# A change to a kernel

A Trainium2 kernel in raw Bass. Each change is traced through the code before it is run; then its result is given, and at the end why.

## The inputs

From the reference program:

~~~python
kernel_name = 'mk_adj_resnorm_d4_adj_512_6e130a'
~~~

The reference program's inputs, by name, type and shape:

~~~text
x: float32 [128, 64, 512]
adj: int32 [64, 64]
L0_gnn_W: float32 [512, 1024]
L0_gnn_b: float32 [512]
L1_gnn_W_heads: float32 [4, 512, 512]
L1_gnn_a_heads: float32 [4, 1024]
L1_gnn_W_out: float32 [2048, 512]
L1_gnn_a_out: float32 [1024]
L1_gnn_w1: float32 [512, 512]
L1_gnn_b1: float32 [512]
L1_gnn_w2: float32 [512, 512]
L1_gnn_b2: float32 [512]
L1_gnn_ln_gamma: float32 [512]
L1_gnn_ln_beta: float32 [512]
L2_gnn_W: float32 [512, 512]
L2_gnn_a_src: float32 [512]
L2_gnn_a_dst: float32 [512]
L3_gnn_W: float32 [512, 512]
L3_gnn_a_src: float32 [512]
L3_gnn_a_dst: float32 [512]
~~~

## The kernel

This version passes the check below. Parts that the changes do not touch are left out, as marked.

~~~python
from contextlib import ExitStack
import concourse.bass as bass
from concourse import mybir
F32 = mybir.dt.float32
F32R = mybir.dt.float32r
I32 = mybir.dt.int32
ALU = mybir.AluOpType
ACT = mybir.ActivationFunctionType
AX_X = mybir.AxisListType.X
P = 128
D = 512
KC = D // P
NODES = 64
HEADS = 4
# ... lines 15 to 22 left out
def capped(n, most):
    return min(n, most) if isinstance(n, int) else n
def split_passes(hi_lhs, lo_lhs, hi_rhs, lo_rhs):
    return ((hi_lhs, hi_rhs), (hi_lhs, lo_rhs), (lo_lhs, hi_rhs))
def product(nc, out, lhs, rhs, chunks, first=True, last=True):
    n = len(chunks)
    for c, (kl, kr) in enumerate(chunks):
        passes = split_passes(lhs[0][:, kl, :], lhs[1][:, kl, :], rhs[0][:, kr, :], rhs[1][:, kr, :])
        for q, (a, b) in enumerate(passes):
            ins = nc.tensor.matmul(out, a, b, start=first and c == 0 and q == 0,
                                   stop=last and c == n - 1 and q == 2)
    return ins
class Attention:
    def __init__(self, nc, mem, ctx, name, heads, slope, scores_psum, turned_psum, mask=None, f_parts=1):
# ... lines 37 to 57 left out
        self.summed, self.leaky, self.masked = sem("summed"), sem("leaky"), sem("masked")
        self.peaked, self.exp_ready, self.inverted = sem("peaked"), sem("exp_ready"), sem("inverted")
        self.prob_ready, self.turned_done, self.turned_ready = (
            sem("prob_ready"), sem("turned_done"), sem("turned_ready"))
    def pool_zero(self, nc):
        nc.gpsimd.memset(self.turned[:], 0.0).then_inc(self.zeroed, 1)
    def pool_diag(self, nc, pool, t, i64):
        pool.wait_ge(self.f_ready, self.f_parts * t + (self.f_parts + 1) // 2)
        ge(pool, self.scores_done, t)
        shape = [P, self.heads, NODES]
        nc.gpsimd.tensor_tensor(self.diag[:], i64[:, None, :].to_broadcast(shape),
                                self.f[:, 0:self.heads, None].to_broadcast(shape),
                                ALU.mult).then_inc(self.diag_ready, 1)
    def pe_scores(self, nc, pe, t, same_graph):
        pe.wait_ge(self.diag_ready, t + 1)
        ge(pe, self.summed, t)
        nc.tensor.matmul(self.scores_psum, same_graph[:], self.diag[:].rearrange("p h j -> p (h j)"),
                         start=True, stop=True).then_inc(self.scores_done, 1)
    def dve_before_exp(self, nc, dve, t, fill):
# ... lines 77 to 80 left out
        nc.vector.tensor_tensor(self.e1[:], self.scores_psum.rearrange("p (h j) -> p h j", h=self.heads),
                                self.f[:, self.heads:, None].to_broadcast(shape), ALU.add
                                ).then_inc(self.summed, 1)
        dve.wait_ge(self.summed, t + 1)
# ... lines 85 to 93 left out
    def act_exp(self, nc, act, t):
        ge(act, self.prob_ready, t)
        act.wait_ge(self.peaked, t + 1)
        ge(act, self.inverted, t)
        nc.scalar.activation(self.ex[:, 0, :], self.e2[:, 0, :], ACT.Exp, bias=self.peak[:],
                             accum_out=self.total[:]).then_inc(self.exp_ready, 1)
    def dve_after_exp(self, nc, dve, t):
        dve.wait_ge(self.exp_ready, t + 1)
        ge(dve, self.prob_ready, t)
        nc.vector.reciprocal(self.inv[:], self.total[:]).then_inc(self.inverted, 1)
    def pool_prob(self, nc, pool, t):
        pool.wait_ge(self.inverted, t + 1)
        pool.wait_ge(self.exp_ready, t + 1)
        ge(pool, self.turned_done, t)
        for g in range(2):
            ins = nc.gpsimd.tensor_tensor(self.prob[:, :, g, :], self.ex[:],
                                          self.inv[:, :, None].to_broadcast([P, self.heads, NODES]), ALU.mult)
        ins.then_inc(self.prob_ready, 1)
    def pe_turn(self, nc, pe, t, ident):
        pe.wait_ge(self.prob_ready, t + 1)
        ge(pe, self.turned_ready, 2 * t)
        for h in range(self.heads):
            ins = nc.tensor.transpose(self.turned_psum[:, h, :],
                                      self.prob[:, h, :, :].rearrange("p g j -> p (g j)"), ident[:])
        ins.then_inc(self.turned_done, 1)
    def act_turned(self, nc, act, t):
        act.wait_ge(self.turned_done, t + 1)
        if isinstance(t, int) and t == 0:
            act.wait_ge(self.zeroed, 1)
        for g in range(2):
            r = slice(g * NODES, (g + 1) * NODES)
            nc.scalar.copy(self.turned[r, :, r], self.turned_psum[r, :, r]).then_inc(self.turned_ready, 1)
class HeadAttention:
    def __init__(self, nc, mem, ctx, name, kept, diag, ones, mask):
# ... lines 128 to 146 left out
        self.summed, self.leaky, self.masked = sem("summed"), sem("leaky"), sem("masked")
        self.peaked, self.shifted, self.exp_ready = sem("peaked"), sem("shifted"), sem("exp_ready")
        self.totalled, self.inverted, self.prob_ready = sem("totalled"), sem("inverted"), sem("prob_ready")
        self.turned_done, self.turned_ready = sem("turned_done"), sem("turned_ready")
    def pool_diag(self, nc, pool, t, p, j, i64):
        pool.wait_ge(self.f_ready[j], 8 * p + HEADS)
        ge(pool, self.scores_done, t)
        hi, lo = self.f_halves[:, 0:HEADS], self.f_halves[:, HEADS:2 * HEADS]
        nc.gpsimd.tensor_tensor(hi, self.f[:, j, 0:HEADS], self.ones[:, 0:HEADS], ALU.mult
                                ).then_inc(self.f_hi_made, 1)
        pool.wait_ge(self.f_hi_made, t + 1)
        nc.gpsimd.tensor_tensor(lo, self.f[:, j, 0:HEADS], hi.bitcast(F32), ALU.subtract
                                ).then_inc(self.f_lo_made, 1)
        pool.wait_ge(self.f_lo_made, t + 1)
        shape = [P, 2 * HEADS, NODES]
        nc.gpsimd.tensor_tensor(self.diag, i64[:, None, :].to_broadcast(shape),
                                self.f_halves[:, :, None].bitcast(F32).to_broadcast(shape),
                                ALU.mult).then_inc(self.diag_ready, 1)
    def pe_scores(self, nc, pe, t, same_graph):
        pe.wait_ge(self.diag_ready, t + 1)
        ge(pe, self.summed, t)
        for half in range(2):
            ins = nc.tensor.matmul(self.scores_psum, same_graph[:].bitcast(F32R),
                                   self.diag[:, half * HEADS:(half + 1) * HEADS, :].rearrange("p h j -> p (h j)"),
                                   start=half == 0, stop=half == 1)
        ins.then_inc(self.scores_done, 1)
    def dve_before_exp(self, nc, dve, t, p, j, fill):
        self.dve_add(nc, dve, t, p, j)
        self.dve_peak(nc, dve, t, fill)
    def dve_add(self, nc, dve, t, p, j):
# ... lines 177 to 179 left out
        nc.vector.tensor_tensor(self.e1, self.scores_psum.rearrange("p (h j) -> p h j", h=HEADS),
                                self.f[:, j, HEADS:, None].to_broadcast(self.shape), ALU.add
                                ).then_inc(self.summed, 1)
    def dve_peak(self, nc, dve, t, fill):
        dve.wait_ge(self.summed, t + 1)
# ... lines 185 to 195 left out
    def act_exp(self, nc, act, t):
        act.wait_ge(self.shifted, t + 1)
        ge(act, self.prob_ready, t)
        ge(act, self.totalled, t)
        nc.scalar.activation(self.ex, self.e1, ACT.Exp).then_inc(self.exp_ready, 1)
    def dve_after_exp(self, nc, dve, t):
        dve.wait_ge(self.exp_ready, t + 1)
        nc.vector.reduce_sum(self.total[:], self.ex, AX_X).then_inc(self.totalled, 1)
        dve.wait_ge(self.totalled, t + 1)
        ge(dve, self.prob_ready, t)
        nc.vector.reciprocal(self.inv[:], self.total[:]).then_inc(self.inverted, 1)
    def pool_prob(self, nc, pool, t):
        pool.wait_ge(self.inverted, t + 1)
        ge(pool, self.turned_done, t)
        for g in range(2):
            ins = nc.gpsimd.tensor_tensor(self.prob[:, :, g, :], self.ex,
                                          self.inv[:, :, None].to_broadcast(self.shape), ALU.mult)
        ins.then_inc(self.prob_ready, 1)
    def pe_turn(self, nc, pe, t, ident):
        pe.wait_ge(self.prob_ready, t + 1)
        ge(pe, self.turned_ready, 2 * t)
        for h in range(HEADS):
            ins = nc.tensor.transpose(self.turned_psum[:, h, :],
                                      self.prob[:, h, :, :].rearrange("p g j -> p (g j)"), ident[:])
        ins.then_inc(self.turned_done, 1)
    def act_turned(self, nc, act, t, p, j, agg_done):
        act.wait_ge(self.turned_done, t + 1)
        ge(act, agg_done, 4 * (p - 1) + 2 + j + 1)
        for g in range(2):
            r = slice(g * NODES, (g + 1) * NODES)
            nc.scalar.copy(self.turned[r, j, :, :], self.turned_psum[r, :, r]).then_inc(self.turned_ready, 1)
# ... lines 227 to 266 left out
class SlotAttention:
    def __init__(self, nc, ctx, name, slot, cols, scores_psum, turned_psum):
# ... lines 269 to 278 left out
        self.scores_done, self.summed, self.leaky = sem("scores_done"), sem("summed"), sem("leaky")
        self.peaked, self.exp_ready, self.inverted = sem("peaked"), sem("exp_ready"), sem("inverted")
        self.gated, self.prob_ready = sem("gated"), sem("prob_ready")
        self.turned_done, self.turned_ready = sem("turned_done"), sem("turned_ready")
    def pool_zero(self, nc):
        nc.gpsimd.memset(self.turned, 0.0).then_inc(self.zeroed, 1)
    def act_exp(self, nc, act, t):
        ge(act, self.prob_ready, t)
        act.wait_ge(self.peaked, t + 1)
        ge(act, self.inverted, t)
        nc.scalar.activation(self.ex[:, 0, :], self.e2[:, 0, :], ACT.Exp, bias=self.peak,
                             accum_out=self.total).then_inc(self.exp_ready, 1)
    def pe_turn(self, nc, pe, t, ident):
        pe.wait_ge(self.prob_ready, t + 1)
        ge(pe, self.turned_ready, 2 * t)
        nc.tensor.transpose(self.turned_psum[:, 0, :], self.prob[:, 0, :, :].rearrange("p g j -> p (g j)"),
                            ident[:]).then_inc(self.turned_done, 1)
    def act_turned(self, nc, act, t):
        act.wait_ge(self.turned_done, t + 1)
        if isinstance(t, int) and t == 0:
            act.wait_ge(self.zeroed, 1)
        for g in range(2):
            r = slice(g * NODES, (g + 1) * NODES)
            nc.scalar.copy(self.turned[r, :, r], self.turned_psum[r, :, r]).then_inc(self.turned_ready, 1)
# ... lines 303 to 335 left out
def gnn_stack_kernel(nc, x, x_turned, adj, W0T, b0, Wh, ah, Wo, ao, w1, b1, w2, b2, gamma, beta,
                     W2, a2s, a2d, W3, a3s, a3d, out):
    B, N, _ = x.shape
    T = B * N // P
# ... lines 340 to 350 left out
    with ExitStack() as top:
# ... lines 352 to 357 left out
        ident = sb("ident", [P, P])
# ... lines 359 to 361 left out
        same_graph = sb("same_graph", [P, P])
        i64 = sb("i64", [P, NODES])
        norm_consts = sb("norm_consts", [P, 3])
        fill1 = sb("fill1", [P, 1])
# ... lines 366 to 375 left out
        NV = 2 * HEADS
        TR = 2
        kept = w_first[:, TR:KC, :].rearrange("p a (b h n) -> p (a b) h n", b=2, h=HEADS)
        at = HeadAttention(nc, top, top, "ah", kept, diag_halves, ones, mask1)
# ... lines 380 to 387 left out
        with ExitStack() as ctx:
# ... lines 389 to 394 left out
            WP = 2
# ... lines 396 to 417 left out
            junk = ctx.enter_context(nc.psum_tensor("junk0", [P, D], F32))
            early_turn = ctx.enter_context(nc.psum_tensor("early_turn", [P, KC, P], F32))
            early_scores = ctx.enter_context(nc.psum_tensor("early_scores", [P, D], F32))
            early_f = early_turn[:, 0, 0:NV]
# ... lines 422 to 515 left out
            def _(pool):
                nc.gpsimd.memset(ident[:], 0.0).then_inc(zeros_set, 1)
                nc.gpsimd.memset(i64[:], 0.0).then_inc(zeros_set, 1)
                nc.gpsimd.memset(adj_bd, 0.0).then_inc(zeros_set, 1)
                nc.gpsimd.memset(same_graph[:], 0.0).then_inc(zeros_set, 1)
                for k, value in enumerate((LN_EPS, -0.5, -1.0)):
                    nc.gpsimd.memset(norm_consts[:, k:k + 1], value).then_inc(consts_set, 1)
                nc.gpsimd.memset(fill1[:], MASKED_L1).then_inc(consts_set, 1)
                nc.gpsimd.memset(ones[:], 1.0).then_inc(consts_set, 1)
                pool.wait_ge(zeros_set, 4)
                for g in range(2):
                    r = slice(g * NODES, (g + 1) * NODES)
                    pool.wait_ge(zeros_set, 4 + g)
                    nc.gpsimd.memset(same_graph[r, r], 1.0).then_inc(consts_set, 1)
                    pool.wait_ge(consts_set, 6 + g)
                    nc.gpsimd.affine_select(out=i64[:], in_=i64[:], compare_op=ALU.not_equal, fill=1.0,
# ... lines 532 to 534 left out
                nc.gpsimd.affine_select(out=ident[:], in_=ident[:], compare_op=ALU.not_equal, fill=1.0,
# ... lines 536 to 554 left out
                def early(t):
                    if t == 52:
                        at.pool_diag(nc, pool, 0, 0, 0, i64)
                    if t == 54:
                        at.pool_diag(nc, pool, 1, 0, 1, i64)
                    if t == 56:
                        pool.wait_ge(v_part, DOTS)
                        pool.wait_ge(v_rows_stored, 16)
                        at.pool_prob(nc, pool, 0)
                    if t == 59:
                        at.pool_prob(nc, pool, 1)
# ... lines 566 to 591 left out
            def _(act):
                for k in range(2 * KC // WP):
                    first = (k * WP + KC) % (2 * KC)
# ... lines 595 to 598 left out
                    nc.scalar.copy(w0[0][:, first:first + WP, :], w0f[k]).then_inc(w0_hi_ready, 1)
# ... lines 600 to 633 left out
                for t in range(T - 16, T):
# ... lines 635 to 640 left out
                    if t == 55:
                        at.act_exp(nc, act, 0)
                    if t == 58:
                        at.act_turned(nc, act, 0, 0, 0, None)
                        at.act_exp(nc, act, 1)
                    if t == 61:
                        at.act_turned(nc, act, 1, 0, 1, None)
                normalise(T - 1, 1)
            @block.vector
            def _(dve):
# ... lines 651 to 672 left out
                for k in range(2 * KC // WP):
                    first = (k * WP + KC) % (2 * KC)
                    dve.wait_ge(w0_hi_ready, k + 1)
                    nc.vector.tensor_tensor(w0[1][:, first:first + WP, :], w0f[k],
                                            w0[0][:, first:first + WP, :].bitcast(F32),
# ... lines 678 to 683 left out
                def keep_f(i):
# ... lines 685 to 687 left out
                    ge(dve, at.summed, i - 1)
# ... lines 689 to 692 left out
                def early(t):
                    if t in (51, 53, 55, 58):
                        keep_f((51, 53, 55, 58).index(t))
                    if t == 54:
                        at.dve_before_exp(nc, dve, 0, 0, 0, fill1)
                    if t == 56:
                        at.dve_after_exp(nc, dve, 0)
                    if t == 57:
                        at.dve_before_exp(nc, dve, 1, 0, 1, fill1)
                    if t == 59:
                        at.dve_after_exp(nc, dve, 1)
# ... lines 704 to 741 left out
            def _(pe):
                def products(t, r):
# ... lines 744 to 747 left out
                    for part in range(2):
# ... lines 749 to 751 left out
                        ins = product(nc, wj_psum[:], xT[b], w0, chunks, first=part == 0, last=part == 1)
                    ins.then_inc(wj_done, 1)
                    ge(pe, own_ready, t - 1)
                    for part in range(2):
# ... lines 756 to 758 left out
                        ins = product(nc, wi_psum[b][:], xT[b], w0, chunks, first=part == 0, last=part == 1)
# ... lines 760 to 766 left out
                nc.tensor.transpose(nb_psum[1][:, 0:P], adj_bd, ident[:]).then_inc(bd_turned, 1)
# ... lines 768 to 773 left out
                def turn_rows():
                    pe.wait_ge(v_kept, HEADS + 2)
                    for k in range(2):
                        ins = nc.tensor.matmul(v_turned[:, k, :], v_cols[:, :, k], ident[:], start=True, stop=True)
                    ins.then_inc(v_turned_done, 1)
                def turn_early(i):
# ... lines 780 to 782 left out
                    if i > 0:
                        pe.wait_ge(at.f_ready[(i - 1) % 2], NV * ((i - 1) // 2 + 1))
                    for c in range(KC):
                        ins = nc.tensor.transpose(early_turn[:, c, :], early_x[:, c * P:(c + 1) * P], ident[:])
# ... lines 787 to 794 left out
                for t in range(T - 16, T):
# ... lines 796 to 801 left out
                    if t == 54:
                        at.pe_scores(nc, pe, 0, same_graph)
                    if t == 56:
                        at.pe_scores(nc, pe, 1, same_graph)
                    if t == 58:
                        at.pe_turn(nc, pe, 0, ident)
                    if t == 61:
                        at.pe_turn(nc, pe, 1, ident)
                    products(t, t % UN)
        with ExitStack() as ctx:
# ... lines 812 to 834 left out
            v_row = sb("v_row", [P, NV, D])
# ... lines 836 to 852 left out
            agg_done, y_hi_ready, y_lo_ready = sem("agg_done"), sem("y_hi_ready"), sem("y_lo_ready")
# ... lines 854 to 856 left out
            wo_done, who_ready, fo_part, uo_done, exo_ready, nego_ready, att_ready = (
                sem("wo_done"), sem("who_ready"), sem("fo_part"), sem("uo_done"), sem("exo_ready"),
                sem("nego_ready"), sem("att_ready"))
# ... lines 860 to 898 left out
            class Gat:
                def __init__(self, name, q, agg, small, sums, own, at, rows, terms, aggS, z):
# ... lines 901 to 905 left out
                    self.agg_done, self.agg_hi_ready, self.agg_lo_ready = (
# ... lines 907 to 925 left out
            def run(eng, step, first=-2):
                for p in range(first, 2):
# ... lines 928 to 932 left out
            def pair(p):
                return not isinstance(p, int) or 0 <= p < PAIRS
            def fresh(p):
                return not isinstance(p, int) or 0 < p < PAIRS
# ... lines 937 to 958 left out
            def halves(i, r):
                first = 2 * (r % 2)
                return first, slice(first, first + 2), (r // 2) % 2
            @block.sync
            def _(sp):
# ... lines 964 to 976 left out
                def load_dots(t):
                    sp.wait_ge(terms_ready, NV * (t - EARLY))
                    sp.dma_start(xd[:], rows(x1_rows, t)).then_inc(xd_loaded, 16)
                def load_agg(p, j):
                    sp.wait_ge(agg_done, 4 * p + 3 + j)
# ... lines 982 to 997 left out
                def step(p):
                    if fresh(p + 2) and later(p):
# ... lines 1000 to 1006 left out
                    if fresh(p + 2):
# ... lines 1008 to 1013 left out
                run(sp, step, first=0)
# ... lines 1015 to 1024 left out
                def load_rows(g, k):
                    first = (HEADS + k - 2) * D
                    for s in range(2):
                        sp.dma_start(g.v_row[:, s, :], v_rows[s, first:first + D].partition_broadcast(P)
# ... lines 1029 to 1066 left out
                sp.wait_ge(agg_done, 4 * PAIRS)
                sp.dma_start(gamma_row[:], gamma.partition_broadcast(P)).then_inc(rows_loaded, 16)
                sp.wait_ge(terms_ready, NV * (T - EARLY))
# ... lines 1070 to 1088 left out
            def _(pool):
                nc.gpsimd.sem_clear(layer0_sems)
                ao_.pool_zero(nc)
                def products_of(t, p, j, ks):
                    for k in ks:
                        if isinstance(t, int) and t == EARLY and k == 0:
                            pool.wait_ge(v_row_loaded, 32)
                        if k == ks[0]:
                            pool.wait_ge(xd_loaded, 16 * (t - EARLY + 1))
                        if k >= TR:
                            ge(pool, at.f_ready[j], NV * p + k - TR + 1)
                        elif not isinstance(t, int) or t > EARLY:
                            ge(pool, at.f_ready[1 - j], NV * (p - 1 + j) + NV + k - TR + 1)
                        nc.gpsimd.tensor_tensor(terms[:, k % TR, :], xd[:], v_row[:, k, :], ALU.mult
                                                ).then_inc(terms_ready, 1)
# ... lines 1104 to 1114 left out
                def step(p):
                    m = p - 1
                    first = 2 * p + 4, p + 2, 0
                    second = 2 * p + 5, p + 2, 1
                    if pair(p + 1):
                        at.pool_diag(nc, pool, 2 * p + 3, p + 1, 1, i64)
                    if fresh(p + 2):
                        products_of(*first, range(0, 1))
                    if pair(p - 2):
                        split_att(2 * (p - 2) + 1, 1)
                    if fresh(p + 2):
                        products_of(*first, range(1, 2))
                    if pair(p + 1):
                        at.pool_prob(nc, pool, 2 * p + 2)
                    if fresh(p + 2):
                        products_of(*first, range(2, 4))
# ... lines 1131 to 1157 stand in the diff
                    if isinstance(t, int) and t == 0:
                        pool.wait_ge(g.v_loaded, 32)
                    pool.wait_ge(ready, t + 1)
                    ge(pool, g.att.f_ready, 2 * t + k - 1)
                    nc.gpsimd.tensor_tensor(g.terms[:, k, :], x, g.v_row[:, k, :], ALU.mult
                                            ).then_inc(g.terms_ready, 1)
                def diag3(g, t):
                    pool.wait_ge(g.att.f_ready, 2 * t + 1)
                    ge(pool, g.att.scores_done, t)
                    nc.gpsimd.tensor_tensor(g.att.diag[:, 0, :], i64[:],
                                            g.att.f[:, 0:1].to_broadcast([P, NODES]), ALU.mult
                                            ).then_inc(g.att.diag_ready, 1)
                def shift_x1(n, r):
                    pool.wait_ge(x1_loaded[r % 2], loads(n, r))
                    ge(pool, z1_ready, n)
# ... lines 1173 to 1201 left out
                ao_.pool_diag(nc, pool, 2 * m, i64)
                ao_.pool_prob(nc, pool, 2 * m)
                ao_.pool_diag(nc, pool, 2 * m + 1, i64)
                pool.wait_ge(rows_loaded, 32)
                shift_x1(0, 0)
                ao_.pool_prob(nc, pool, 2 * m + 1)
# ... lines 1208 to 1217 left out
            def _(act):
                def dots(t, p, j, ks):
                    for k in ks:
                        if k == 0:
                            ge(act, at.diag_ready, t - 1)
                        if k == HEADS:
                            ge(act, at.summed, t - 1)
                        act.wait_ge(terms_ready, NV * (t - EARLY) + k + 1)
                        nc.scalar.activation(terms[:, k % TR, :], terms[:, k % TR, :], ACT.Identity,
                                             accum_out=at.f[:, j, k:k + 1]).then_inc(at.f_ready[j], 1)
                def y_hi(p, q, n):
                    j, side = EVICTED[n]
                    act.wait_ge(agg_done, 4 * p + 2 * q + j + 1)
# ... lines 1231 to 1237 left out
                def exp(k, half):
                    act.wait_ge(h_done, 2 * k + half + 1)
                    ge(act, hT_lo_ready, 2 * (k - 1) + half + 1)
                    nc.scalar.activation(ex[half][:], hp[half][:], ACT.Exp).then_inc(ex_ready, 1)
                def h_hi(k, half):
                    act.wait_ge(hv_ready, 2 * k + half + 1)
                    ge(act, wo_done, 2 * (k - 1) + half + 1)
                    nc.scalar.copy(hT[0][:, 2 * half:2 * half + 2, :].rearrange("p c n -> p (c n)"), ex[half][:]
                                   ).then_inc(hT_hi_ready, 1)
# ... lines 1247 to 1252 left out
                def out_exp(s):
                    act.wait_ge(uo_done, s + 1)
                    ge(act, nat_made, s)
                    nc.scalar.activation(attT[:], shared[:], ACT.Exp).then_inc(exo_ready, 1)
                def split_att(s, j, pairs_done):
                    act.wait_ge(att_ready, s + 1)
# ... lines 1259 to 1262 left out
                def step(p):
                    m = p - 1
                    k = 4 * p
                    first = 2 * p + 4, p + 2, 0
                    second = 2 * p + 5, p + 2, 1
                    if pair(m):
                        h_hi(k - 1, 1)
                    if pair(p - 2):
                        out_exp(2 * (p - 2) + 1)
                    exp(k, 0)
                    if pair(p + 1):
                        at.act_exp(nc, act, 2 * p + 2)
                    if fresh(p + 2):
                        dots(*first, (0,))
                    if pair(p - 2):
                        split_att(2 * (p - 2) + 1, 1, p - 1)
# ... lines 1279 to 1298 stand in the diff
                        at.act_exp(nc, act, 2 * p + 3)
                    y_hi(p, 1, 3)
                    h_hi(k + 1, 0)
                    if fresh(p + 2):
                        dots(*first, (5, 6))
# ... lines 1304 to 1337 stand in the diff
                            y_hi(p + 1, 0, n)
                    if fresh(p + 2):
                        dots(*second, (6,))
                    if pair(p + 1):
                        y_hi(p + 1, 0, 3)
                    h_hi(k + 3, 0)
                    if fresh(p + 2):
                        dots(*second, (7,))
                for n in range(4):
                    y_hi(0, 0, n)
                run(act, step, first=0)
                def agg_hi3(g, t):
                    act.wait_ge(g.agg_done, t + 1)
                    ge(act, g.sums_done, t)
                    nc.scalar.copy(g.aggS[0][:], g.agg[:]).then_inc(g.agg_hi_ready, 1)
                def turned3(g, t):
                    ge(act, g.agg_done, t)
                    g.att.act_turned(nc, act, t)
                def dot3(g, t, k):
                    ge(act, (g.att.diag_ready, g.att.summed)[k], t)
# ... lines 1358 to 1370 left out
                def h1_relu(i, r, bank=hp[1]):
                    first, _, _ = halves(i, r)
                    act.wait_ge(h1_done, i + 1)
                    ge(act, h1T_lo_ready, i)
                    for c in range(2):
                        own = slice(c * 2 * P, (c + 1) * 2 * P)
                        ins = nc.scalar.activation(h1[:, own], bank[:, own], ACT.Relu,
                                                   bias=b1_col[:, first + c:first + c + 1])
# ... lines 1379 to 1392 left out
                def step3(n, r):
# ... lines 1394 to 1397 left out
                    if live(n, 2):
                        g2.att.act_exp(nc, act, n - 2)
# ... lines 1400 to 1424 left out
                    if live(n, 4):
                        g3.att.act_exp(nc, act, n - 4)
# ... lines 1427 to 1438 left out
                    if isinstance(n, int) and n == 2:
                        out_exp(T - 1)
# ... lines 1441 to 1444 left out
                h_hi(4 * m + 3, 1)
                act.wait_ge(h_done, 8 * PAIRS)
                weights_hi(0)
                out_exp(2 * m - 1)
# ... lines 1449 to 1453 left out
                ao_.act_exp(nc, act, 2 * m)
# ... lines 1455 to 1457 left out
                ao_.act_turned(nc, act, 2 * m)
# ... lines 1459 to 1461 left out
                ao_.act_exp(nc, act, 2 * m + 1)
                out_exp(2 * m)
                h1_relu(3, 3)
                h1_hi(3, 3)
                act.wait_ge(terms_ready, NV * (T - EARLY))
                ao_.act_turned(nc, act, 2 * m + 1)
# ... lines 1468 to 1474 left out
            def _(dve):
# ... lines 1476 to 1491 left out
                def h_lo(k, half):
                    dve.wait_ge(hT_hi_ready, 2 * k + half + 1)
                    own = slice(2 * half, 2 * half + 2)
                    nc.vector.tensor_tensor(hT[1][:, own, :].rearrange("p c n -> p (c n)"), ex[half][:],
                                            hT[0][:, own, :].bitcast(F32).rearrange("p c n -> p (c n)"),
                                            ALU.subtract).then_inc(hT_lo_ready, 1)
                def out_f(s, j, junk=junk, fresh_junk=False):
                    dve.wait_ge(who_ready, s + 1)
                    ge(dve, ao_.diag_ready, s)
                    ge(dve, ao_.summed, s)
                    ge(dve, ao_.f_ready, s)
                    if not fresh_junk:
                        ge(dve, att_hi_stored, 16 * (s - j))
                        ge(dve, att_lo_made, s - j)
                        if j == 1:
                            ge(dve, att_stored, 4 * 16 * (s - 1))
                    nc.vector.tensor_tensor_reduce(
                        out=junk, in0=who[j][:], in1=ao_row[:, 0, :], scale=1.0, scalar=0.0,
                        op0=ALU.mult, op1=ALU.add, accum_out=ao_.f[:, 1:2]).then_inc(fo_part, 1)
                    dve.wait_ge(fo_part, s + 1)
                    nc.vector.tensor_tensor_reduce(
                        out=junk, in0=who[j][:], in1=ao_row[:, 1, :], scale=1.0, scalar=0.0,
                        op0=ALU.mult, op1=ALU.add, accum_out=ao_.f[:, 0:1]).then_inc(ao_.f_ready, 1)
                def out_elu(s):
# ... lines 1516 to 1519 left out
                    nc.vector.tensor_tensor(attT[:], shared[:], attT[:], ALU.max).then_inc(att_ready, 1)
# ... lines 1521 to 1528 left out
                def step(p):
                    m = p - 1
                    k = 4 * p
                    if pair(m):
                        h_lo(k - 1, 1)
                    if pair(p - 2):
                        natural(2 * (p - 2), 0)
                    if pair(p + 1):
                        at.dve_before_exp(nc, dve, 2 * p + 2, p + 1, 0, fill1)
                    if pair(p - 2):
                        out_elu(2 * (p - 2) + 1)
                    elu(k, 0)
                    if pair(p + 1):
                        at.dve_after_exp(nc, dve, 2 * p + 2)
                    elu(k, 1)
                    h_lo(k, 0)
                    if pair(p + 1):
                        at.dve_add(nc, dve, 2 * p + 3, p + 1, 1)
                    if pair(m):
                        out_f(2 * m, 0)
                    if pair(p - 2):
                        natural(2 * (p - 2) + 1, 1)
                    h_lo(k, 1)
# ... lines 1552 to 1579 stand in the diff
                        for n in range(4):
                            y_lo(p + 1, 0, n)
                    h_lo(k + 3, 0)
                for n in range(4):
                    y_lo(0, 0, n)
                dve.wait_ge(a_loaded, 16)
                run(dve, step, first=0)
                def weights_lo(k):
                    for c in range(KC):
                        dve.wait_ge(w_hi_parts, k * KC + c + 1)
                        nc.vector.tensor_tensor(w_lo[:, k * KC + c, :], stage[k % 2][:, c, :],
                                                w_hi[:, k * KC + c, :].bitcast(F32), ALU.subtract
                                                ).then_inc(w_lo_parts, 1)
                def agg_lo(g, t):
                    dve.wait_ge(g.agg_hi_ready, t + 1)
                    nc.vector.tensor_tensor(g.aggS[1][:], g.agg[:], g.aggS[0][:].bitcast(F32), ALU.subtract
                                            ).then_inc(g.agg_lo_ready, 1)
                def scores(g, t):
# ... lines 1598 to 1600 left out
                    nc.vector.scalar_tensor_tensor(a.e1[:, 0, :], a.scores_psum, a.f[:, 1:2], bias23[:],
                                                   ALU.add, ALU.add).then_inc(a.summed, 1)
                def leaky(g, t):
                    a = g.att
                    dve.wait_ge(a.summed, t + 1)
# ... lines 1606 to 1699 left out
                h_lo(4 * m + 3, 1)
# ... lines 1701 to 1704 left out
                out_f(2 * m, 0, ex[0][:], True)
                ao_.dve_before_exp(nc, dve, 2 * m, fill1)
                h1_lo(0, 0)
                ao_.dve_after_exp(nc, dve, 2 * m)
                out_f(2 * m + 1, 1, ex[0][:], True)
# ... lines 1710 to 1712 left out
                ao_.dve_before_exp(nc, dve, 2 * m + 1, fill1)
                h1_lo(2, 2)
                ao_.dve_after_exp(nc, dve, 2 * m + 1)
                dve.wait_ge(rows_loaded, 32)
                first_norm(0, 0)
                dve.wait_ge(terms_ready, NV * (T - EARLY))
# ... lines 1719 to 1725 left out
            def _(pe):
                def aggregate(p, q, before):
                    a = 2 * p + q
                    for j in range(2):
                        pe.wait_ge(at.turned_ready, 2 * (2 * p + j + 1))
# ... lines 1731 to 1740 left out
                        ins.then_inc(agg_done, 1)
                def banks_free(p, q):
                    pe.wait_ge(y_lo_ready, 4 * (2 * p + q) + 4)
                def project(p, h, half):
                    k = 4 * p + h
                    side = h % 2
                    if half == 0:
                        pe.wait_ge(y_lo_ready, 4 * (2 * p + h // 2) + 2 + 2 * side)
                    ge(pe, hv_ready, 2 * (k - 1) + half + 1)
                    for s in range(2):
                        f = slice((2 * half + s) * P, (2 * half + s + 1) * P)
                        for c in range(KC):
                            passes = split_passes(big_hi[:, h * KC + c, f], big_lo[:, h * KC + c, f],
                                                  yT[0][:, side, c, :], yT[1][:, side, c, :])
                            for i, (a, b) in enumerate(passes):
                                ins = nc.tensor.matmul(hp[half][:, s * 2 * P:(s + 1) * 2 * P], a, b,
                                                       start=c == 0 and i == 0, stop=c == KC - 1 and i == 2)
                    ins.then_inc(h_done, 1)
                def out_part(m, h, c):
                    k = 4 * m + h
                    pe.wait_ge(hT_lo_ready, 2 * k + c // 2 + 1)
                    for j in range(2):
                        if h == 0 and c == 0:
                            ge(pe, who_ready, 2 * (m - 1) + j + 1)
                        own = slice(j * P, (j + 1) * P)
                        w = (HEADS + h) * KC + c
                        passes = split_passes(hT[0][:, c, own], hT[1][:, c, own], big_hi[:, w, :], big_lo[:, w, :])
                        for i, (a, b) in enumerate(passes):
                            ins = nc.tensor.matmul(wop[j][:], a, b, start=h == 0 and c == 0 and i == 0,
                                                   stop=h == HEADS - 1 and c == KC - 1 and i == 2)
                    if c % 2 == 1:
                        ins.then_inc(wo_done, 1)
                def out_sums(s, j):
                    pe.wait_ge(ao_.turned_ready, 2 * s + 2)
                    for c in range(KC):
                        ins = nc.tensor.matmul(shared[:, c * P:(c + 1) * P], who[j][:, c * P:(c + 1) * P],
                                               ao_.turned[:, 0, :], start=True, stop=True)
                    ins.then_inc(uo_done, 1)
                def step(p):
                    m = p - 1
                    def scores_read():
# ... lines 1782 to 1790 stand in the diff
                    if pair(m):
                        for c in range(KC):
                            out_part(m, 3, c)
                    if pair(p + 1):
# ... lines 1795 to 1803 stand in the diff
                    banks_free(p, 1)
# ... lines 1805 to 1826 stand in the diff
                    for c in range(KC):
                        out_part(p, 2, c)
                    if pair(p + 1):
                        banks_free(p + 1, 0)
                    if pair(m):
                        out_sums(2 * m + 1, 1)
                    if pair(p + 2):
                        at.pe_scores(nc, pe, 2 * p + 4, same_graph)
                def nothing_before():
                    pass
                aggregate(0, 0, nothing_before)
                banks_free(0, 0)
                at.pe_scores(nc, pe, 2, same_graph)
                run(pe, step, first=0)
                def aggregate3(g, t, x):
                    pe.wait_ge(g.att.turned_ready, 2 * t + 2)
                    ge(pe, g.agg_lo_ready, t)
                    for c in range(KC):
                        ins = nc.tensor.matmul(g.agg[:, c, :], x[:, c * P:(c + 1) * P], g.att.turned[:, 0, :],
                                               start=True, stop=True)
                    ins.then_inc(g.agg_done, 1)
                def project3(g, t, part):
                    if part == 0:
                        pe.wait_ge(g.agg_lo_ready, t + 1)
# ... lines 1851 to 1854 left out
                    ins = product(nc, g.sums[:], g.aggS, (w_hi, w_lo),
                                  [(c, g.q + c) for c in range(2 * part, 2 * part + 2)],
                                  first=part == 0, last=part == 1)
                    if part == 1:
                        ins.then_inc(g.sums_done, 1)
                def spread(g, t):
                    pe.wait_ge(g.att.diag_ready, t + 1)
                    ge(pe, g.att.turned_ready, 2 * t)
                    nc.tensor.matmul(g.att.scores_psum, same_graph[:], g.att.diag[:, 0, :],
                                     start=True, stop=True).then_inc(g.att.scores_done, 1)
                def first_half(i, r, bank=hp[1]):
                    first, _, b = halves(i, r)
                    pe.wait_ge(attS_loaded[b], pair_loads(i, r))
                    ge(pe, h1_ready, i)
                    for s in range(2):
                        f = slice((first + s) * P, (first + s + 1) * P)
# ... lines 1871 to 1877 left out
                def second_product(n, r, part):
# ... lines 1879 to 1883 left out
                    ins = product(nc, bank_b[:], [half[:, :, own] for half in h1T[b]], (w_hi, w_lo),
                                  [(c, KC + c) for c in range(2 * part, 2 * part + 2)],
                                  first=part == 0, last=part == 1)
# ... lines 1887 to 1892 left out
                def step3(n, r):
# ... lines 1894 to 1912 left out
                    if isinstance(n, int) and n == 2:
                        pe.wait_ge(att_ready, T - 1)
                        out_sums(T - 1, 1)
                    if isinstance(n, int) and n == 3:
                        pe.wait_ge(att_ready, T)
                    if isinstance(n, int) and n == 2:
                        spare_passes(3)
                    if live(n, 2):
                        g2.att.pe_turn(nc, pe, n - 2, ident)
                    if isinstance(n, int) and n == T + 3:
                        g3.att.pe_turn(nc, pe, n - 4, ident)
# ... lines 1924 to 1931 left out
                    if live(n, 4) and not (isinstance(n, int) and n == T + 3):
                        g3.att.pe_turn(nc, pe, n - 4, ident)
# ... lines 1934 to 1936 left out
                for c in range(KC):
                    out_part(m, 3, c)
# ... lines 1939 to 1941 left out
                pe.wait_ge(at.summed, T)
                ao_.pe_scores(nc, pe, 2 * m, same_graph)
                first_half(1, 1, hp[0])
                pe.wait_ge(at.turned_ready, 2 * T)
                ao_.pe_turn(nc, pe, 2 * m, ident)
                first_half(2, 2)
                out_sums(2 * m, 0)
                pe.wait_ge(ao_.turned_ready, 2 * (2 * m + 1))
                ao_.pe_scores(nc, pe, 2 * m + 1, same_graph)
# ... lines 1951 to 1954 left out
                pe.wait_ge(ao_.summed, 2 * m + 2)
                ao_.pe_turn(nc, pe, 2 * m + 1, ident)
# ... lines 1957 to 1959 left out
                pe.wait_ge(ao_.turned_ready, 2 * T)
# ... lines 1961 to 1990 left out
~~~

## The check

Each version is built for the chip and then run in the instruction-level simulator with its race detector on. The run must end, and the outputs must be finite and agree with the reference within bounds. A version can fail by a data race, a semaphore race, a deadlock, NaN or inf, wrong values, a read of memory that it has not written, or a refusal by the build. The simulator fills memory that was never written with NaN and refuses most reads of bytes that still belong to an earlier tile.

## Change 1, to the kernel above

~~~diff
--- before.py
+++ after.py
@@ -1131,27 +1131,24 @@
                     if pair(m):
                         ao_.pool_diag(nc, pool, 2 * m, i64)
                     if fresh(p + 2):
-                        products_of(*first, range(4, 6))
-                    if pair(m):
-                        ao_.pool_prob(nc, pool, 2 * m)
-                    if fresh(p + 2):
-                        products_of(*first, range(6, NV))
+                        products_of(*first, range(4, NV))
                     if pair(p + 2):
                         at.pool_diag(nc, pool, 2 * p + 4, p + 2, 0, i64)
-                    if pair(m):
-                        ao_.pool_diag(nc, pool, 2 * m + 1, i64)
                     if pair(p + 1):
                         at.pool_prob(nc, pool, 2 * p + 3)
-                    if fresh(p + 2):
-                        products_of(*second, range(0, 2))
+                    if pair(m):
+                        ao_.pool_prob(nc, pool, 2 * m)
+                        ao_.pool_diag(nc, pool, 2 * m + 1, i64)
+                    if fresh(p + 2):
+                        products_of(*second, range(0, 4))
                     if pair(m):
                         ao_.pool_prob(nc, pool, 2 * m + 1)
                     if fresh(p + 2):
-                        products_of(*second, range(2, 5))
+                        products_of(*second, range(4, 6))
                     if pair(m):
                         split_att(2 * m, 0)
                     if fresh(p + 2):
-                        products_of(*second, range(5, NV))
+                        products_of(*second, range(6, NV))
                 at.pool_diag(nc, pool, 2, 1, 0, i64)
                 run(pool, step, first=0)
                 def products3(g, t, k, x, ready):
@@ -1279,20 +1276,18 @@
                     exp(k, 1)
                     h_hi(k, 0)
                     if fresh(p + 2):
-                        dots(*first, (1, 2))
+                        dots(*first, (1,))
                     if pair(m):
                         keep_wo(m, 0)
                     h_hi(k, 1)
                     if pair(m):
                         keep_wo(m, 1)
                     if fresh(p + 2):
-                        dots(*first, (3,))
+                        dots(*first, (2, 3))
                     exp(k + 1, 0)
                     if fresh(p + 2):
                         dots(*first, (4,))
                     exp(k + 1, 1)
-                    if pair(m):
-                        ao_.act_exp(nc, act, 2 * m)
                     for n in range(3):
                         y_hi(p, 1, n)
                     if pair(p + 1):
@@ -1304,34 +1299,36 @@
                     h_hi(k + 1, 1)
                     if pair(p + 1):
                         at.act_turned(nc, act, 2 * p + 2, p + 1, 0, agg_done)
-                    if pair(m):
-                        ao_.act_turned(nc, act, 2 * m)
                     if fresh(p + 2):
                         dots(*first, (7,))
+                    if pair(m):
+                        ao_.act_exp(nc, act, 2 * m)
                     exp(k + 2, 0)
                     if fresh(p + 2):
                         dots(*second, (0,))
                     exp(k + 2, 1)
-                    if pair(m):
-                        out_exp(2 * m)
-                        ao_.act_exp(nc, act, 2 * m + 1)
+                    if pair(p + 1):
+                        at.act_turned(nc, act, 2 * p + 3, p + 1, 1, agg_done)
+                    if pair(m):
+                        ao_.act_turned(nc, act, 2 * m)
                     if fresh(p + 2):
                         dots(*second, (1,))
                     h_hi(k + 2, 0)
                     if pair(m):
+                        ao_.act_exp(nc, act, 2 * m + 1)
+                    if fresh(p + 2):
+                        dots(*second, (2,))
+                    h_hi(k + 2, 1)
+                    if pair(m):
+                        out_exp(2 * m)
+                    if fresh(p + 2):
+                        dots(*second, (3,))
+                    exp(k + 3, 0)
+                    if pair(m):
+                        ao_.act_turned(nc, act, 2 * m + 1)
                         split_att(2 * m, 0, m + 1)
                     if fresh(p + 2):
-                        dots(*second, (2, 3))
-                    h_hi(k + 2, 1)
-                    if pair(p + 1):
-                        at.act_turned(nc, act, 2 * p + 3, p + 1, 1, agg_done)
-                    if pair(m):
-                        ao_.act_turned(nc, act, 2 * m + 1)
-                    if fresh(p + 2):
-                        dots(*second, (4,))
-                    exp(k + 3, 0)
-                    if fresh(p + 2):
-                        dots(*second, (5,))
+                        dots(*second, (4, 5))
                     exp(k + 3, 1)
                     if pair(p + 1):
                         for n in range(3):
@@ -1552,28 +1549,27 @@
                     elu(k + 1, 0)
                     if pair(p + 1):
                         at.dve_peak(nc, dve, 2 * p + 3, fill1)
-                    if pair(m):
-                        ao_.dve_before_exp(nc, dve, 2 * m, fill1)
                     elu(k + 1, 1)
-                    if pair(m):
-                        ao_.dve_after_exp(nc, dve, 2 * m)
                     for n in range(4):
                         y_lo(p, 1, n)
                     h_lo(k + 1, 0)
-                    if pair(m):
-                        out_f(2 * m + 1, 1)
                     if pair(p + 1):
                         at.dve_after_exp(nc, dve, 2 * p + 3)
                     h_lo(k + 1, 1)
+                    if pair(m):
+                        ao_.dve_before_exp(nc, dve, 2 * m, fill1)
+                        out_f(2 * m + 1, 1)
+                        ao_.dve_after_exp(nc, dve, 2 * m)
                     elu(k + 2, 0)
                     elu(k + 2, 1)
                     if pair(m):
                         ao_.dve_before_exp(nc, dve, 2 * m + 1, fill1)
+                    h_lo(k + 2, 0)
                     if pair(m):
                         ao_.dve_after_exp(nc, dve, 2 * m + 1)
+                    h_lo(k + 2, 1)
+                    if pair(m):
                         out_elu(2 * m)
-                    h_lo(k + 2, 0)
-                    h_lo(k + 2, 1)
                     elu(k + 3, 0)
                     elu(k + 3, 1)
                     if pair(p + 1):
@@ -1782,9 +1778,9 @@
                         pe.wait_ge(at.summed, capped(2 * p + 4, T))
                         if pair(m):
                             ge(pe, att_ready, 2 * (p - 2) + 2)
-                            pe.wait_ge(ao_.summed, 2 * m + 1)
                     def turned_read():
                         if pair(m):
+                            pe.wait_ge(att_ready, 2 * m + 1)
                             pe.wait_ge(ao_.turned_ready, 2 * (2 * m + 2))
                     project(p, 0, 0)
                     project(p, 0, 1)
@@ -1795,9 +1791,6 @@
                         at.pe_scores(nc, pe, 2 * p + 3, same_graph)
                     project(p, 1, 0)
                     project(p, 1, 1)
-                    if pair(m):
-                        pe.wait_ge(at.summed, capped(2 * p + 4, T))
-                        ao_.pe_scores(nc, pe, 2 * m, same_graph)
                     aggregate(p, 1, scores_read)
                     for c in range(KC):
                         out_part(p, 0, c)
@@ -1805,22 +1798,28 @@
                     if pair(p + 1):
                         at.pe_turn(nc, pe, 2 * p + 2, ident)
                     if pair(m):
-                        ao_.pe_turn(nc, pe, 2 * m, ident)
+                        ao_.pe_scores(nc, pe, 2 * m, same_graph)
                     project(p, 2, 0)
                     project(p, 2, 1)
-                    if pair(m):
-                        pe.wait_ge(at.turned_ready, capped(2 * (2 * p + 3), 2 * T))
+                    if pair(p + 1):
+                        at.pe_turn(nc, pe, 2 * p + 3, ident)
+                    if pair(m):
+                        pe.wait_ge(ao_.summed, 2 * m + 1)
+                        ao_.pe_turn(nc, pe, 2 * m, ident)
+                    out_part(p, 1, 0)
+                    out_part(p, 1, 1)
+                    if pair(m):
+                        pe.wait_ge(ao_.turned_ready, 2 * (2 * m + 1))
+                        ao_.pe_scores(nc, pe, 2 * m + 1, same_graph)
+                    out_part(p, 1, 2)
+                    out_part(p, 1, 3)
+                    if pair(m):
+                        pe.wait_ge(at.turned_ready, capped(2 * (2 * p + 4), 2 * T))
                         out_sums(2 * m, 0)
-                        ao_.pe_scores(nc, pe, 2 * m + 1, same_graph)
-                    for c in range(KC):
-                        out_part(p, 1, c)
+                    project(p, 3, 0)
                     if pair(m):
                         pe.wait_ge(ao_.summed, 2 * m + 2)
                         ao_.pe_turn(nc, pe, 2 * m + 1, ident)
-                        pe.wait_ge(att_ready, 2 * m + 1)
-                    if pair(p + 1):
-                        at.pe_turn(nc, pe, 2 * p + 3, ident)
-                    project(p, 3, 0)
                     project(p, 3, 1)
                     if pair(p + 1):
                         aggregate(p + 1, 0, turned_read)
~~~

### Trace

1. The diff, hunk by hunk.
- Pool: `products_of(*first, ...)` becomes `range(4, NV)`. `ao_.pool_prob(2m)` and `ao_.pool_diag(2m+1)` move behind `at.pool_prob(2p+3)`. The second slot's products split as 0-3, 4-5, 6-7.
- ACT: `dots` is regrouped. `ao_.act_exp(2m)` moves before `exp(k+2, 0)`, `at.act_turned(2p+3)` and `ao_.act_turned(2m)` after `exp(k+2, 1)`, `out_exp(2m)` after `h_hi(k+2, 1)`, and `ao_.act_turned(2m+1)` after `exp(k+3, 0)`.
- DVE: the `ao_` softmax of 2m moves after `h_lo(k+1, 1)`, with `out_f(2m+1, 1)` inside it. `out_elu(2m)` moves after `h_lo(k+2, 1)`.
- PE closures: `scores_read` loses `ao_.summed`; `turned_read` gains `att_ready >= 2m+1`.
- PE body: `ao_.pe_scores(2m)` moves after `aggregate(p, 1)`. `at.pe_turn(2p+3)` moves before `ao_.pe_turn(2m)`. `out_sums(2m)` moves before `project(p, 3, 0)`, and the plain `pe.wait_ge(att_ready, 2 * m + 1)` goes.

2. Pool against ACT, p=2, m=1, k=8. Could the regrouped products and dots lock, given two `terms` slots (TR=2)? Product k needs dot k-2. Products 4-7 of the first slot need dots 2-5, and ACT issues dots 2, 3 before `exp(9, 0)`, 4 after it, 5 and 6 after `h_hi(9, 0)`. Pool's `ao_.pool_prob(2)` comes after product 7, and ACT's `ao_.act_exp(2)` comes after dot 7, so it is reachable. Second-slot product 3 needs dot 1, which follows `ao_.act_turned(2)`. That needs `ao_.pe_turn(2)`, which needs `ao_.pool_prob(2)`, issued before the second-slot products. No cycle.

3. `at.pool_diag(2p+4)` needs `f_ready[0] >= 8(p+2)+4`, met by dots 0-3, and `scores_done >= 2p+4`, met by PE's early scores of 2p+3. `at.pool_prob(2p+3)` needs `turned_done >= 2p+3`, given by PE's `at.pe_turn(2p+2)`. Both are reachable.

4. The `ao_` chain. `ao_.pe_scores(2)` needs diag 3 increments and precedes `project(2, 2, *)`. DVE runs before(2), `out_f(3)`, after(2). `out_f(3)` needs `ao_.diag_ready >= 3`, `ao_.summed >= 3` and `ao_.f_ready >= 3`, all met by slot 2. Pool then makes diag(3). PE scores(3) waits for `ao_.turned_ready >= 6`, two increments from each of slots 0, 1, 2. DVE before(3) then runs, followed by ACT exp(3), Pool prob(3) and PE turn(3). PE issues `out_part(2, 1, 3)` and `out_sums(2)` before it blocks on `ao_.summed >= 4`, so ACT's `h_hi(10, 1)` (`wo_done`) and `out_exp(2)` are served. `exp(11, 0)` gets `project(2, 3, 0)`. No circular wait appears.

5. Is the scores bank safe with `ao_.summed` removed from `scores_read`? `ao_.pe_scores(2m)` now comes after `aggregate(p, 1)` and `banks_free(p, 1)`, which waits for `y_lo_ready >= 4(2p+1)+4`. The at scores were already read at `at.summed >= 2p+4` inside that aggregation. The new `ao_.summed >= 2m+1` precedes turn(2m), and `ao_.turned_ready` precedes scores(2m+1). This closes even if `ao_` scores and turned share a bank.

6. `shared` has PE as writer in `out_sums`, ACT as reader in `out_exp`, and DVE as reader in `tensor_tensor(attT[:], shared[:], attT[:], ALU.max).then_inc(att_ready, 1)`. `out_sums(2m)` now waits for `at.turned_ready` 2(2p+4), capped at 2T, which covers both turns before it. For the next `out_sums` write, `out_sums(2m+1, 1)`, the previous values must have been read: `att_ready >= 2m+1`. What now supplies that? Its own wait is only `pe.wait_ge(ao_.turned_ready, 2 * s + 2)`.

7. The only replacement is in `turned_read`, passed to `aggregate(p + 1, 0, turned_read)`, which stands under `if pair(p + 1)`. In a middle trip, p=2, the closure is handed to an aggregation before `out_sums(3, 1)`; its call lines in `aggregate` are left out, but this is where the wait would happen. In the last trip p = PAIRS-1, an integer. `pair(PAIRS)` is false, so there is no aggregation and no such wait, while `pair(m)` with m = PAIRS-2 is true and `out_sums(2m+1, 1)` still runs. The ACT tail's `out_exp(2 * m - 1)`, with its m = PAIRS-1 (it waits for `h_done` 8·PAIRS), consumes exactly this slot, so that trip exists.

8. Does another wait close it indirectly? PE's waits after `out_sums(2m, 0)` in that trip, apart from the `y_lo_ready` wait in `project(p, 3, 0)`, which `banks_free(p, 1)` has already met, are:
- `project(p, 3, half)`: `hv_ready` up to 2(4p+2)+2, the elu of k+2, which precedes `out_elu(2m)` on DVE;
- `ao_.summed >= 2m+2` and the turn of 2m+1: DVE before/after(2m+1), again before `out_elu(2m)`;
- `out_part(p, 2, c)`: `hT_lo_ready` up to 2(k+2)+2, which is `h_lo(k+2, 1)`, the call just before `out_elu(2m)`;
- `ao_.turned_ready >= 2(2m+2)`: ACT's copy after `out_exp(2m)` and `exp(k+3, 0)`. ACT waits for `att_ready` only later, in `split_att(2m, 0, m+1)`.
None requires the DVE read to finish. The ACT read precedes the turned copy on ACT's queue, but the DVE max has no edge to PE.

9. The access is real: `out_elu(2m)` reads the whole of `shared`, and `out_sums(2m+1)` writes its four 128-column pieces with `start=True`. It is a PSUM read by VectorE against a TensorE write of the same bank and quadrants. The Trainium skill's PSUM page says this must be guarded by a semaphore per bank and quadrant, since hardware does not arbitrate. The removed unconditional wait was that guard in the last trip.

10. Weighing. The waits of steps 2-4 resolve, so the run should reach the last trip. The forecast is an unordered PE write of `shared` against DVE's `out_elu(2(PAIRS-2))`, missing on every schedule as an ordering edge, whether or not the values come out wrong. A race report should come first.

Verdict before the run: it fails with a data race (chance of passing: 8 in 100).

### Result

The version failed with a data race.

~~~text
PsumBankConflict: PSUM bank conflict (core 0): PE WRITE(agg_b) and the earlier DVE READ(agg_b) both use PSUM bank 6, partitions 0-31, and nothing orders them: the earlier instruction is DVE instruction #2905 and engine PE is only synchronized with DVE instructions through #2903.
Prior Instruction I-7921 : DVE TensorTensor wait:S[nego_ready]>=61 out=[dt.float32@attT_set:[[512, 128], [1, 512]]] in=[dt.float32@agg_b_set:[[1024, 128], [1, 512]], dt.float32@attT_set:[[512, 128], [1, 512]]] op=AluOpType.max  update:S[att_ready]++1
Current Instruction I-11434 :  PE Matmult wait:S[ao_turned_ready]>=124 out=[dt.float32@agg_b_set:[[1024, 128], [1, 128]]] in=[dt.float32@ao_turned_set:[[128, 128], [1, 128]], dt.float32@who1_set:[[512, 128], [1, 128]]] start_tensor_calc=True stop_tensor_calc=True tile_size=(128, 128) tile_position=(0, 0) 
~~~

## Trying a fix

Step 7 found it. PE's `ao_turned_ready>=124` is 2s+2 with s=61, so `out_sums(61, 1)`; DVE's `nego_ready>=61` matches `out_elu(60)`, hence m=30 and p=31, the last trip. The unconditional `att_ready >= 2m+1` must return directly before that write, outside `turned_read`.

~~~diff
--- before.py
+++ after.py
@@ -1829,4 +1829,5 @@
                         banks_free(p + 1, 0)
                     if pair(m):
+                        pe.wait_ge(att_ready, 2 * m + 1)
                         out_sums(2 * m + 1, 1)
                     if pair(p + 2):
~~~

Count 61 of `att_ready` is the completion of `out_elu(60)`, so the write to `shared` follows its DVE read. Middle trips already wait for this count in `turned_read`. No cycle appears: `out_elu(2m)` needs `out_sums(2m, 0)` and `out_exp(2m)`, and PE has by then issued `project(p, 3, 1)` and all of `out_part(p, 2, c)`. The remaining risk is a fault in the tail, whose lines are partly left out. Chance of passing: 84 in 100.

The patched version passed the check.

The run confirms the guard within the check; the patched version was not run on a chip. It cures the fault and keeps the reordering. Two limits: "must return directly before" is too strong, since an earlier place after `out_sums(2m, 0)` can supply the order, and "Middle trips already wait" rests on call lines left out of `aggregate`. The printed lines show no second place to mend.

## Why change 1 failed

The deciding rule is from the Trainium skill's PSUM page: TensorE and VectorE accesses to one bank and quadrant need a semaphore between them. Before the change, PE's `pe.wait_ge(att_ready, 2 * m + 1)` stood under `pair(m)` and protected the read in every trip that writes. On a chip, hardware neither arbitrates nor stalls: an overlap raises `PSUM_COLLISION` and can corrupt the read, and PE may overwrite values before the max reads them.

The trace in hindsight. The forecast was right. Steps 7 and 8 decided it: the last trip has no aggregation to run `turned_read`, and no other PE wait covers the DVE max. Step 10 named the unordered read.

Step 7 rested on left-out call lines in `aggregate` for middle trips; the last trip needs none of them. Step 5 covers `ao_` scores against `ao_` turns; any bank shared with `at`'s turns is not printed.

The pass of the patched version agrees, for the check, with the no-deadlock findings of steps 2 to 4 and with step 5 on removing `ao_.summed` from `scores_read`.

To carry over. When a change moves a semaphore wait from straight-line code into a callback or a differently guarded call, evaluate both guards for the first and last trips. Confirm that each later PSUM write is still ordered after every earlier read of its bank and quadrant by another engine, by a wait on that reader's increment or through other waits that follow it.
